# A change to a kernel

A Trainium2 kernel in raw Bass. Each change is traced through the code before it is run; then its result is given, and at the end why.

## The inputs

From the reference program:

~~~python
kernel_name = 'mk_hybrid_d1_jaxref_r8_1b7d6d'
~~~

The reference program's inputs, by name, type and shape:

~~~text
L0_attn_a_x: float32 [2, 1024, 128]
L0_attn_a_wq: float32 [128, 128]
L0_attn_a_wk: float32 [128, 128]
L0_attn_a_wv: float32 [128, 128]
L0_attn_b_norm_w: float32 [128]
L0_attn_b_in_proj_w: float32 [772, 128]
L0_attn_b_conv_w: float32 [512, 1, 4]
L0_attn_b_conv_b: float32 [512]
L0_attn_b_dt_bias: float32 [4]
L0_attn_b_A_log: float32 [4]
L0_attn_b_D: float32 [4]
L0_attn_b_gnorm_w: float32 [256]
L0_attn_b_out_proj_w: float32 [128, 256]
L0_ffn_router_w: float32 [8, 128]
L0_ffn_W1: float32 [8, 128, 512]
L0_ffn_b1: float32 [8, 512]
L0_ffn_W2: float32 [8, 512, 128]
L0_ffn_b2: float32 [8, 128]
~~~

## The kernel

This version passes the check below. Parts that the changes do not touch are left out, as marked.

~~~python
from contextlib import ExitStack
import concourse.bass as bass
from concourse import mybir
F32 = mybir.dt.float32
BF16 = mybir.dt.bfloat16
U32 = mybir.dt.uint32
ALU = mybir.AluOpType
ACT = mybir.ActivationFunctionType
AX = mybir.AxisListType
P = 128
BATCH, SEQ, D = 2, 1024, 128
TOK = BATCH * SEQ
TILES = TOK // P
BT = SEQ // P
HEADS, HD = 16, 8
UNITS = BATCH * HEADS
EPS = 1e-5
EXPERTS, FF = 8, 512
FT = FF // P
CAP = 320
CT = 3
SLOTS = (EXPERTS - 1) * CAP
ROWS = SLOTS + TOK
ROW = D + 1
FILL = 112
QUAD = 32
EARLY = 2
STEPS = 4 * TILES
RANK_RING = 6
INNER, STATE, TAPS = 256, 128, 4
SHEADS, SW = 4, 64
XC = INNER // P
CONV = XC + 2
PROJ = 2 * INNER + 2 * STATE + SHEADS
LAST = P - 1
TINY = 1e-9
PARTS = 3
SROWS = PARTS * PARTS * HD
KROWS = 96
ATT_SCALE = float(HD) ** -0.5
FINISH = 5
ROWS_OUT = 9
RING = 4
LOADS = PARTS + 1
HALF = 512
VCOL = 32
UCOL = HD + 1
PAIRS = UNITS // 2
def bass_hybrid(nc, t, out, stage=9):
    ctx = ExitStack()
    with ctx:
        def sb(name, shape, dt=F32):
            return ctx.enter_context(nc.sbuf_tensor(name, shape, dt))
        def pb(name, shape, dt=F32):
            return ctx.enter_context(nc.psum_tensor(name, shape, dt))
        def sem(name):
            return ctx.enter_context(nc.semaphore(name))
        def dram(name, shape, dt=F32):
            return nc.dram_tensor(name, shape, dt, kind="Internal").ap()
        qparts_dram = dram("qparts_dram", [UNITS, PARTS, HD, SEQ], BF16)
        kparts_dram = dram("kparts_dram", [UNITS, PARTS, HD, SEQ], BF16)
        sorted_dram = [dram(f"sorted_dram{f}", [ROWS, ROW]) for f in range(2)]
        y_dram = [dram(f"y_dram{f}", [TOK + SLOTS, D]) for f in range(2)]
        x = sb("x", [P, TILES, D])
        xn = sb("xn", [P, TILES, ROW])
        xnT = sb("xnT", [P, TOK])
        stats = sb("stats", [P, TILES, 6])
        meanvar = sb("meanvar", [P, TILES, 2])
        rstd = sb("rstd", [P, TILES])
        neghalf = sb("neghalf", [P, TILES])
        ident = sb("ident", [P, P])
        ident16 = sb("ident16", [P, P], BF16)
        w1 = sb("w1", [P, EXPERTS, FF])
        w2 = sb("w2", [P, EXPERTS, FT, D])
        b1T = sb("b1T", [P, EXPERTS * FT])
        b1rows = sb("b1rows", [EXPERTS * FT, P])
        b2 = sb("b2", [P, EXPERTS, D])
        router = sb("router", [EXPERTS, D])
        routerT = sb("routerT", [P, QUAD])
        left = sb("left", [P, EXPERTS])
        own_row = sb("own_row", [P, TILES])
        tri_tiny = sb("tri_tiny", [P, 7 * P])
        ones = sb("ones", [P, P])
        zeros = sb("zeros", [P, D])
        z_log = sb("z_log", [P, TILES, EXPERTS])
        e_log = sb("e_log", [P, TILES, EXPERTS])
        w_log = sb("w_log", [P, TILES, EXPERTS])
        onehot = sb("onehot", [P, TILES, EXPERTS], BF16)
        r8 = sb("r8", [P, 9, TILES])
        slot = sb("slot", [P, TILES], U32)
        win_rows = sb("win_rows", [P, 6, P])
        wdt_rows = sb("wdt_rows", [SHEADS, P])
        wout_rows = sb("wout_rows", [P, INNER])
        winT = sb("winT", [P, 6 * P])
        wdtT = sb("wdtT", [P, QUAD])
        woutT = sb("woutT", [P, XC, D])
        norm_w = sb("norm_w", [P, 1])
        gnorm_w = sb("gnorm_w", [P, XC])
        conv_w = sb("conv_w", [P, CONV, TAPS])
        conv_b = sb("conv_b", [P, CONV])
        d_col = sb("d_col", [P, XC])
        dt_bias = sb("dt_bias", [P, SHEADS])
        a_log = sb("a_log", [P, SHEADS])
        neg_a = sb("neg_a", [P, SHEADS])
        after = sb("after", [P, P])
        upto = sb("upto", [P, P])
        dt = sb("dt", [P, TILES, SHEADS])
        log_decay = sb("log_decay", [P, TILES, SHEADS])
        sp_tmp = sb("sp_tmp", [P, 6, TILES * SHEADS])
        rms = sb("rms", [P, TILES])
        ysum = sb("ysum", [P, TILES])
        scope = ExitStack()
        def sb(name, shape, dt=F32):
            return scope.enter_context(nc.sbuf_tensor(name, shape, dt))
        rot = sb("rot", [P, P])
        cosT = sb("cosT", [P, SEQ])
        sinT = sb("sinT", [P, SEQ])
        wqkv = sb("wqkv", [P, 3, P])
        wT = sb("wT", [P, 5, P])
        rope_a = sb("rope_a", [P, RING, HALF])
        rope_b = sb("rope_b", [P, RING, HALF])
        parts16 = sb("parts16", [P, 2, PARTS, TOK], BF16)
        values = sb("values", [P, UNITS, BT, HD])
        vstage = sb("vstage", [P, 2, BT, VCOL])
        qa = sb("qa", [P, 4, SEQ], BF16)
        ka = sb("ka", [P, 4, SEQ], BF16)
        negmax = sb("negmax", [P, 2, BT])
        maxrest = sb("maxrest", [P, 2, BT])
        maxparts = sb("maxparts", [P, PARTS, BT], BF16)
        maxrows = sb("maxrows", [PARTS * BT, 2, P], BF16)
        probs = sb("probs", [P, 4, SEQ])
        o_sb = sb("o_sb", [P, HALF])
        osum = sb("osum", [P, BT, 2 * UCOL])
        orec = sb("orec", [P, BT, 2])
        att = sb("att", [P, UNITS, BT, HD])
        scope.close()
        diag = sb("diag", [P, TILES, P])
        prow = sb("prow", [P, TOK])
        before = sb("before", [P, RANK_RING, HALF], BF16)
        hidden = sb("hidden", [P, 2, FT, HALF])
        y_sb = sb("y_sb", [P, 2, 4, D])
        sorted_x = sb("sorted_x", [P, EXPERTS, CT, ROW])
        dest = sb("dest", [P, EXPERTS, CT], U32)
        sortedT = sb("sortedT", [P, SLOTS])
        gathered = sb("gathered", [P, TILES, D])
        scope.close()
        before_conv = sb("before_conv", [P, CONV, BATCH, TAPS - 1 + SEQ])
# ... lines 148 to 290 left out
        def past(eng, semaphore, value):
            if not isinstance(value, int) or value > 0:
                eng.wait_ge(semaphore, value)
        def groups(eng, body):
            body(0, 0)
            with eng.Fori(1, UNITS // 4 - 1) as g:
                body(g, 1)
            body(UNITS // 4 - 1, 2)
        def hs(f, e, i):
            return (4 * FT + (EXPERTS - 1) * FT) * f + (i if e == 0 else 4 * FT + (e - 1) * FT + i)
# ... lines 301 to 305 left out
        def convolved(u):
            return u // (CONV * BATCH), u // CONV % BATCH, u % CONV
        def conv_out(u):
            h, b, c = convolved(u)
            return xbc[:, c, b * SEQ + h * HALF:b * SEQ + (h + 1) * HALF]
        def chunk_tile(i):
            return (i % 2) * BT + i // 2
        def tr_bank(k, i):
            return bank[(0 if k == 1 else 6) + i % 2]
        def acts(f):
            return (4 * FT + (EXPERTS - 1) * FT // 2) * f
        def part(n, k):
            b, side, h = (n - 1) // 4, (n - 1) // 2 % 2, (n - 1) % 2
            return parts16[:, side, k, b * SEQ + h * HALF:b * SEQ + (h + 1) * HALF]
        def ys(f, i):
            return (EXPERTS + 3) * f + i
# ... lines 322 to 375 left out
            def load(n, j):
                past(sp, s_sc, 16 * (n - 3))
                for a in range(PARTS):
                    src = qparts_dram[bass.ds(n, 1), a].to_broadcast([PARTS, HD, SEQ])
                    sp.dma_start(qa[a * PARTS * HD:(a + 1) * PARTS * HD, j % 4, :], src).then_inc(s_load[j % 4], 16)
                src = kparts_dram[bass.ds(n, 1)].rearrange("u c d n -> u (c d) n").to_broadcast([PARTS, PARTS * HD, SEQ])
                sp.dma_start(ka[0:SROWS, j % 4, :], src).then_inc(s_load[j % 4], 16)
            def max_rows_in(n, j):
                sp.wait_ge(s_mc, n + 1)
                for part in range(PARTS):
                    sp.dma_start(qa[KROWS + part:KROWS + part + 1, j % 4, :],
                                 maxrows[part * BT:(part + 1) * BT, j % 2, :]).then_inc(s_mrow, 16)
# ... lines 388 to 428 left out
            def sorted_rows(f):
                sp.wait_ge(s_scat, 16 * TILES * (f + 1))
                for e in range(1, EXPERTS):
                    r0 = (e - 1) * CAP
                    sp.dma_start(sorted_x[:, e, 0:2, :], sorted_dram[f][r0:r0 + 2 * P, :].rearrange("(m p) d -> p m d", p=P)).then_inc(s_srt[e], 16)
                    sp.dma_start(sorted_x[0:CAP - 2 * P, e, 2, :], sorted_dram[f][r0 + 2 * P:r0 + CAP, :]).then_inc(s_srt[e], 16)
# ... lines 435 to 445 left out
        def _(pool):
# ... lines 447 to 450 left out
            def rsqrt(k, src, batches=range(BATCH)):
                for b in batches:
                    pool.wait_ge(s_ln, 2 * k + b + 1)
                    tl = slice(b * BT, (b + 1) * BT)
                    pool.tensor_tensor(src[:, tl], src[:, tl], neghalf[:, tl], ALU.pow).then_inc(s_rstd, 1)
# ... lines 456 to 485 left out
            def weigh(p):
                pool.wait_ge(s_od, p + 1)
                pool.tensor_tensor(att[:, bass.ds(2 * p, 2), :, :],
                                   osum[:].rearrange("p t (u c) -> p u t c", u=2)[:, :, :, 0:HD],
                                   orec[:].rearrange("p t u -> p u t").unsqueeze(3).to_broadcast([P, 2, BT, HD]),
                                   ALU.mult).then_inc(s_at, 1)
# ... lines 492 to 497 left out
            def body(g, where):
                for j in range(4):
                    n = 4 * g + j
                    past(pool, s_pv, 4 * (4 * g + j - 1))
                    pool.tensor_tensor(vstage[:, j % 2, :, (j % 2) * UCOL:(j % 2) * UCOL + HD],
                                       values[:, bass.ds(4 * g + j, 1), :, :].rearrange("p u t d -> p (u t) d"),
                                       zeros[:, 0:BT * HD].rearrange("p (t d) -> p t d", t=BT), ALU.add).then_inc(s_vst, 1)
                    if j % 2 == 0 and (where > 0 or j > 0):
                        weigh(2 * g + j // 2 - 1)
                    if where < 2 or j < 2:
                        max_parts(n + 2, j)
                    if where == 2 and j == 2 and stage >= 1:
                        rsqrt(1, rstd, [0])
            groups(pool, body)
# ... lines 512 to 530 left out
            def state_space(k):
# ... lines 532 to 536 left out
                def segments(i):
                    T = chunk_tile(i)
                    if i == 0:
                        pool.wait_ge(m_dec, 1)
                    past(pool, m_df, i - 1)
                    pool.tensor_tensor(seg[:, i % 2, :, :], after[:].unsqueeze(1).to_broadcast([P, SHEADS, P]),
                                       log_decay[:, T, :].unsqueeze(2).to_broadcast([P, SHEADS, P]), ALU.mult).then_inc(m_ua, 1)
                thin = [P, SHEADS, SW]
                segments(0)
                for i in range(TILES + 3):
# ... lines 547 to 559 left out
                    if i >= 3:
                        T = chunk_tile(i - 3)
# ... lines 562 to 570 left out
        def _(dve):
            steps = [0]
            def link(ins):
                steps[0] += 1
                ins.then_inc(s_dve, 1)
                dve.wait_ge(s_dve, steps[0])
            def layernorm(b, k):
                for i in range(b * BT, (b + 1) * BT):
                    ins = dve.bn_stats(stats[:, i, :], x[:, i, :])
                link(ins)
                for i in range(b * BT, (b + 1) * BT):
                    ins = dve.bn_aggr(meanvar[:, i, :], stats[:, i, :])
                link(ins)
                tl = slice(b * BT, (b + 1) * BT)
                dve.tensor_scalar(rstd[:, tl], meanvar[:, tl, 1], EPS, None, ALU.add).then_inc(s_ln, 1)
            def normalise(b, k):
                dve.wait_ge(s_rstd, 2 * k + b + 1)
                for i in range(b * BT, (b + 1) * BT):
                    ins = dve.tensor_scalar(xn[:, i, 0:D], x[:, i, :], meanvar[:, i, 0:1], rstd[:, i:i + 1],
                                            ALU.subtract, ALU.mult)
                ins.then_inc(s_xn, 1)
# ... lines 592 to 594 left out
                dve.wait_ge(s_xin[b], 16)
                layernorm(b, 0)
                normalise(b, 0)
            def rope_products(n):
                pos = slice((n - 1) % 2 * HALF, ((n - 1) % 2 + 1) * HALF)
                dve.wait_ge(s_proj, n)
                past(dve, s_parts, n - RING)
                dve.tensor_tensor(rope_a[:, n % RING, :], bank[(2 * n) % 4], cosT[:, pos], ALU.mult)
                dve.tensor_tensor(rope_b[:, n % RING, :], bank[(2 * n + 1) % 4], sinT[:, pos], ALU.mult).then_inc(s_projc, 1)
            def second_rest(n):
                dve.wait_ge(s_p2, n)
                dve.tensor_tensor(rope_a[:, n % RING, :], rope_b[:, n % RING, :], part(n, 1), ALU.subtract).then_inc(s_r2, 1)
            dve.wait_ge(s_const, 32)
            for n in range(1, 8 + 3):
                if n <= 8:
                    rope_products(n)
                if n >= 3:
                    second_rest(n - 2)
                if n == 3:
                    dve.memset(ka[:].bitcast(F32), 0.0).then_inc(s_init, 1)
            def maxima(n, j, tiles):
                past(dve, s_pl, 4 * (n - 1) - 2)
                for i in tiles:
                    dve.wait_ge(s_ms, BT * n + i + 1)
                    dve.tensor_reduce(negmax[:, j % 2, i:i + 1], mbank[:, i % 2, :], AX.X, ALU.max,
                                      negate=True).then_inc(s_mx, 1)
            def finish(p):
                dve.wait_ge(s_ot, p + 1)
                past(dve, s_at, p)
                for qh in range(2):
                    src = bank[7].rearrange("p (b e q c) -> p b q c e", b=4, e=2, q=2)[:, :, qh, 0:2 * UCOL, :]
                    dve.tensor_reduce(osum[:, qh * 4:(qh + 1) * 4, :], src, AX.X, ALU.add).then_inc(s_oa, 1)
                dve.wait_ge(s_oa, 2 * p + 2)
                dve.reciprocal(orec[:], osum[:].rearrange("p t (u c) -> p t u c", u=2)[:, :, :, HD]).then_inc(s_od, 1)
            def residual(b):
                tl = slice(b * BT, (b + 1) * BT)
                dve.wait_ge(s_at, HEADS // 2 * (b + 1))
                link(dve.tensor_tensor(x[:, tl, :].rearrange("p t (h d) -> p t h d", h=HEADS),
                                       x[:, tl, :].rearrange("p t (h d) -> p t h d", h=HEADS),
                                       att[:, b * HEADS:(b + 1) * HEADS, :, :].rearrange("p h t d -> p t h d"), ALU.add))
            maxima(0, 0, range(BT))
            maxima(1, 1, range(BT))
            def body(g, where):
                for j in range(4):
                    n = 4 * g + j
                    ahead = where < 2 or j < 2
                    if ahead:
                        maxima(n + 2, j, range(FINISH))
                    if j % 2 == 0 and (where > 0 or j > 0):
                        finish(2 * g + j // 2 - 1)
                    if where == 2 and j == 0:
                        residual(0)
                    if where == 2 and j == 1 and stage >= 1:
                        layernorm(0, 1)
                    if where == 2 and j == 2 and stage >= 1:
                        normalise(0, 1)
                    if ahead:
                        maxima(n + 2, j, range(FINISH, BT))
            groups(dve, body)
            finish(PAIRS - 1)
            residual(1)
            def experts(f, k):
                if f == 0:
                    layernorm(1, k)
                    normalise(1, k)
                else:
                    for b in range(BATCH):
                        layernorm(b, k)
                    for b in range(BATCH):
                        normalise(b, k)
                top, total_e, prob, left_of, rank, chosen, place, base, elsewhere = (r8[:, i, :] for i in range(9))
                wide = [P, TILES, EXPERTS]
                dve.wait_ge(s_rt, f + 1)
                logits = bank[4].rearrange("p (c q e) -> p q c e", c=4, q=4)[:, :, :, 0:EXPERTS]
                link(dve.tensor_reduce(top.rearrange("p (q c) -> p q c", q=4), logits, AX.X, ALU.max))
                link_to(dve.tensor_tensor(z_log[:].rearrange("p (q c) e -> p q c e", q=4), logits,
                                          top.rearrange("p (q c) -> p q c", q=4).unsqueeze(3).to_broadcast([P, 4, 4, EXPERTS]),
                                          ALU.subtract), s_zl, f + 1)
                if f == 0:
                    dve.wait_ge(s_moew, 16 * 6)
                leftb = left[:].unsqueeze(1).to_broadcast(wide)
                link(dve.scalar_tensor_tensor(w_log[:], z_log[:], 0.0, leftb, ALU.is_equal, ALU.mult))
                dve.wait_ge(s_el, f + 1)
                dve.tensor_reduce(left_of, w_log[:], AX.X, ALU.max)
                link(dve.tensor_reduce(total_e, e_log[:], AX.X, ALU.add))
                link(dve.reciprocal(prob, total_e))
                for c in range(4):
                    dve.tensor_tensor(diag[:, 4 * c:4 * c + 4, :], ident[:].unsqueeze(1).to_broadcast([P, 4, P]),
                                      prob[:, 4 * c:4 * c + 4].unsqueeze(2).to_broadcast([P, 4, P]), ALU.mult).then_inc(s_dg, 1)
                dve.tensor_tensor(onehot[:], leftb, left_of.unsqueeze(2).to_broadcast(wide), ALU.is_equal).then_inc(s_oh, 1)
                dve.tensor_scalar(elsewhere, left_of, float(EXPERTS), None, ALU.is_lt)
                link(dve.scalar_tensor_tensor(base, left_of, -float(CAP), own_row[:], ALU.mult, ALU.subtract))
                link(dve.tensor_scalar(base, base, float(SLOTS), None, ALU.add))
                if f == 0:
                    dve.tensor_scalar(xn[:, :, D], own_row[:], -float(SLOTS), None, ALU.add)
                def slots(g):
                    tl = slice(4 * g, 4 * g + 4)
                    dve.wait_ge(s_rk, STEPS * f + TILES * (g + 1))
                    link(dve.tensor_tensor(w_log[:, tl, :], bank[g][:, 0:4 * EXPERTS].rearrange("p (t e) -> p t e", t=4),
                                           onehot[:, tl, :], ALU.mult))
                    link(dve.tensor_reduce(rank[:, tl], w_log[:, tl, :], AX.X, ALU.add))
                    dve.scalar_tensor_tensor(chosen[:, tl], rank[:, tl], float(CAP), elsewhere[:, tl], ALU.is_lt, ALU.mult)
                    link(dve.tensor_tensor(place[:, tl], rank[:, tl], base[:, tl], ALU.add))
                    link(dve.tensor_tensor(place[:, tl], place[:, tl], chosen[:, tl], ALU.mult))
                    dve.tensor_tensor(slot[:, tl], place[:, tl], own_row[:, tl], ALU.add).then_inc(s_slot, 1)
                for n in range(STEPS):
                    g, j = n // TILES, n % TILES
                    if j == 0:
                        dve.wait_ge(s_pwc, 4 * f + g + 1)
                    past(dve, s_rk, STEPS * f + max(0, n - RANK_RING + 1))
                    pj = prob[:, j:j + 1]
                    columns = prow[:, g * HALF:(g + 1) * HALF]
                    if j // 4 == g:
                        own = (3 - j % 4) * P
                        ins = dve.scalar_tensor_tensor(before[:, n % RANK_RING, :], columns, pj, tri_tiny[:, own:own + HALF], ALU.subtract, ALU.is_lt)
                    else:
                        ins = dve.tensor_scalar(before[:, n % RANK_RING, :], columns, pj, None, ALU.is_lt if g < j // 4 else ALU.is_le)
                    ins.then_inc(s_bf, 1)
                    if g > 0 and j == 3:
                        slots(g - 1)
                    if n in (30, 54):
                        y_out(f, n // 54)
                slots(3)
                y_out(f, 2)
                y_out(f, 3)
                for e in range(1, EXPERTS):
                    sorted_out(f, e)
                    if e > 1:
                        for i in (1, 3):
                            hidden_out(f, e - 1, i)
                    if e > 2:
                        y_out(f, 3 + e - 2)
                for i in (1, 3):
                    hidden_out(f, EXPERTS - 1, i)
                y_out(f, 3 + EXPERTS - 2)
                y_out(f, 3 + EXPERTS - 1)
            def sorted_out(f, e):
                dve.wait_ge(s_st, (EXPERTS - 1) * f + e)
                dve.tensor_copy(sortedT[:, (e - 1) * CAP:e * CAP], bank[(4, 7)[e % 2]][:, 0:CAP]).then_inc(s_stc, 1)
                dve.wait_ge(s_srt[e], 32 * (f + 1))
                dve.tensor_copy(dest[:, e, 0:2], sorted_x[:, e, 0:2, D])
                dve.tensor_copy(dest[0:CAP - 2 * P, e, 2:3], sorted_x[0:CAP - 2 * P, e, 2, D:ROW]).then_inc(s_dest, 1)
            def add_experts(f, groups_of_tiles):
                for g in groups_of_tiles:
                    dve.wait_ge(s_ga[g], 16 * (f + 1))
                    ins = dve.tensor_tensor(x[:, 4 * g:4 * g + 4, :], x[:, 4 * g:4 * g + 4, :],
                                            gathered[:, 4 * g:4 * g + 4, :], ALU.add)
                link(ins)
            def link_to(ins, semaphore, value):
                ins.then_inc(semaphore, 1)
                dve.wait_ge(semaphore, value)
            def hidden_out(f, e, i):
                h = hs(f, e, i)
                dve.wait_ge(s_h, h + 1)
                dve.wait_ge(s_y, ys(f, 3) if e == 1 else ys(f, 3 + e - 2) + 1)
                dve.tensor_scalar(hidden[:, e % 2, i, 0:CAP], bank[i][:, 0:CAP], b1T[:, e * FT + i:e * FT + i + 1], 0.0,
                                  ALU.add, ALU.max).then_inc(s_hv, 1)
            def y_out(f, i):
                yi = ys(f, i)
                dve.wait_ge(s_y, yi + 1)
                if yi >= 2:
                    dve.wait_ge(*after_store[yi - 2])
                if i < 4:
                    dve.tensor_tensor(y_sb[:, yi % 2, :, :], bank[6].rearrange("p (m d) -> p m d", m=4),
                                      b2[:, 0, :].unsqueeze(1).to_broadcast([P, 4, D]), ALU.add).then_inc(s_yc, 1)
                else:
                    e = i - 3
                    src = bank[5 + e % 2].rearrange("p (m d) -> p m d", m=4)
                    dve.tensor_tensor(y_sb[:, yi % 2, 0:2, :], src[:, 0:2, :],
                                      b2[:, e, :].unsqueeze(1).to_broadcast([P, 2, D]), ALU.add)
                    dve.tensor_tensor(y_sb[0:CAP - 2 * P, yi % 2, 2, :], src[0:CAP - 2 * P, 2, :],
                                      b2[0:CAP - 2 * P, e, :], ALU.add).then_inc(s_yc, 1)
            def softplus():
                v, e, z, z2, p, q = (sp_tmp[:, i, :] for i in range(6))
                by_head = "p (t h) -> p t h"
                dve.wait_ge(m_dt, 1)
                link(dve.tensor_tensor(v.rearrange("p (q c h) -> p q c h", q=4, c=4),
                                       bank[4].rearrange("p (c q h) -> p q c h", c=4, q=4)[:, :, :, 0:SHEADS],
                                       dt_bias[:].unsqueeze(1).unsqueeze(1).to_broadcast([P, 4, 4, SHEADS]), ALU.add))
                dve.scalar_tensor_tensor(q, v, -1.0, v, ALU.mult, ALU.min).then_inc(m_dt, 1)
                dve.wait_ge(m_de, 1)
                link(dve.tensor_scalar(z2, e, 2.0, None, ALU.add))
                link(dve.reciprocal(p, z2))
                link(dve.tensor_tensor(z, e, p, ALU.mult))
                link(dve.tensor_tensor(z2, z, z, ALU.mult))
                link(dve.tensor_scalar(p, z2, 1.0 / 17, None, ALU.mult))
                for n in range(15, 1, -2):
                    link(dve.scalar_tensor_tensor(p, p, 1.0 / n, z2, ALU.add, ALU.mult))
                link(dve.scalar_tensor_tensor(q, p, 1.0, z, ALU.add, ALU.mult))
                link(dve.tensor_scalar(q, q, 2.0, None, ALU.mult))
                link(dve.scalar_tensor_tensor(dt[:].rearrange("p t h -> p (t h)"), v, 0.0, q, ALU.max, ALU.add))
                dve.tensor_tensor(log_decay[:], dt[:], neg_a[:].unsqueeze(1).to_broadcast([P, TILES, SHEADS]),
                                  ALU.mult).then_inc(m_dec, 1)
            def state_space(k):
                for b in range(BATCH):
                    add_experts(0, [2 * b, 2 * b + 1])
                    layernorm(b, k)
                for b in range(BATCH):
                    tl = slice(b * BT, (b + 1) * BT)
                    dve.wait_ge(s_rstd, 2 * k + b + 1)
                    link(dve.tensor_tensor(rms[:, tl], meanvar[:, tl, 1], rstd[:, tl], ALU.mult))
                    link(dve.tensor_tensor(rms[:, tl], rms[:, tl], rstd[:, tl], ALU.mult))
                    dve.tensor_scalar(rms[:, tl], rms[:, tl], EPS, None, ALU.add).then_inc(s_ln, 1)
                for b in range(BATCH):
                    for i in range(b * BT, (b + 1) * BT):
                        ins = dve.tensor_scalar(xn[:, i, 0:D], x[:, i, :], meanvar[:, i, 0:1], rstd[:, i:i + 1],
                                                ALU.subtract, ALU.mult)
                    ins.then_inc(m_xn, 1)
                dve.wait_ge(s_nega, 1)
                link(dve.tensor_scalar(neg_a[:], neg_a[:], -1.0, None, ALU.mult))
                softplus()
                def convolve(u):
                    h, b, c = convolved(u)
                    dve.wait_ge(m_tap, u + 1)
                    for w in range(1, TAPS):
                        ins = dve.scalar_tensor_tensor(conv_out(u), before_conv[:, c, b, h * HALF + w:h * HALF + w + HALF],
                                                       conv_w[:, c, w:w + 1], conv_out(u), ALU.mult, ALU.add)
                        if w < TAPS - 1:
                            link(ins)
                    ins.then_inc(m_conv, 1)
                for u in range(CONV * BATCH):
                    convolve(u)
                def chunk_a(i):
                    T, r = chunk_tile(i), i % 2
                    wide = [P, SHEADS, P]
                    thin = [P, SHEADS, SW]
                    dve.wait_ge(m_g, i + 1)
                    dve.tensor_tensor(cb[:, r, :], bank[1][:, 0:P], upto[:], ALU.mult).then_inc(m_gm, 1)
                    dve.wait_ge(m_B, i + 1)
                    past(dve, m_y, i - 1)
                    past(dve, m_xdd, i - 1)
                    dve.tensor_tensor(xd[:, r, :, :], bank[0][:, 0:INNER].rearrange("p (h w) -> p h w", h=SHEADS),
                                      dt[:, T, :].unsqueeze(2).to_broadcast(thin), ALU.mult).then_inc(m_xd, 1)
                    dve.wait_ge(m_L, i + 1)
                    dve.wait_ge(m_gm, i + 1)
                    dve.tensor_tensor(mix[:, r, :, :], decay[:, r, :, :], cb[:, r, :].unsqueeze(1).to_broadcast(wide),
                                      ALU.mult).then_inc(m_M, 1)
                def state_output(i):
                    T, r = chunk_tile(i), i % 2
                    if i // 2 > 0:
                        dve.wait_ge(m_yo, i - 1)
                        dve.tensor_tensor(y_before[:, r, :, :], bank[1][:, P:P + INNER].rearrange("p (h w) -> p h w", h=SHEADS),
                                          grown[:, 0, T, :].unsqueeze(2).to_broadcast([P, SHEADS, SW]), ALU.mult).then_inc(m_yb, 1)
# ... lines 838 to 857 left out
                def chunk_c(i):
                    T = chunk_tile(i)
                    dve.wait_ge(m_o, i + 1)
                    dve.tensor_scalar(ysum[:, T:T + 1], bank[6 + i % 2][:, P:P + 1], 1.0 / INNER, EPS, ALU.mult,
                                      ALU.add).then_inc(m_ms, 1)
                def chunk_d(i):
                    T = chunk_tile(i)
                    dve.wait_ge(m_rs, i + 1)
                    if i == 0:
                        dve.wait_ge(m_res, 1)
                    dve.scalar_tensor_tensor(x[:, T, :], bank[6 + i % 2][:, 0:P], ysum[:, T:T + 1], x[:, T, :],
                                             ALU.mult, ALU.add).then_inc(m_fin, 1)
# ... lines 870 to 894 left out
        def _(act):
# ... lines 896 to 899 left out
            def transposed(k, groups_of_tiles=range(4)):
                for i in [4 * k + g for g in groups_of_tiles]:
                    act.wait_ge(s_tr, i + 1)
                    act.activation(xnT[:, (i % 4) * HALF:(i % 4 + 1) * HALF], tr_bank(k, i), ACT.Copy).then_inc(s_trc, 1)
# ... lines 904 to 922 left out
            def body(g, where):
                for j in range(4):
                    n = 4 * g + j
                    for i in range(16):
# ... lines 927 to 929 left out
                        act.activation(probs[:, (i // 2) % 4, (i % 2) * HALF:(i % 2 + 1) * HALF], bank[4 + i % 2],
                                       ACT.Exp, scale=ATT_SCALE).then_inc(s_pr, 1)
                        if i == 2 and j % 2 == 0 and (where > 0 or j > 0):
                            o_copy(2 * g + j // 2 - 1)
                        if i == ROWS_OUT and (where < 2 or j < 3):
                            rows_out(n + 1, j + 1)
            def rows_out(n, j):
                act.wait_ge(s_mt, n + 1)
                past(act, s_mrow, 16 * PARTS * (n - 1))
                act.activation(maxrows[:, j % 2, :], mtrans, ACT.Copy).then_inc(s_mc, 1)
            rows_out(0, 0)
            def o_copy(p):
                act.wait_ge(s_pv, 8 * (p + 1))
                past(act, s_ot, p)
                act.activation(o_sb[:], bank[6], ACT.Copy).then_inc(s_oc, 1)
            groups(act, body)
            o_copy(PAIRS - 1)
            def relu(f, e, i, cols, src, dst):
                h = hs(f, e, i)
                act.wait_ge(s_h, h + 1)
                act.activation(dst, src, ACT.Relu, bias=b1T[:, e * FT + (i % FT):e * FT + (i % FT) + 1]).then_inc(s_ha, 1)
            def experts(f, k):
# ... lines 952 to 960 left out
                for i in range(16):
                    g = i // FT
                    if i == EARLY:
                        for c in range(4):
                            act.wait_ge(s_pw, 4 * f + c + 1)
                            act.activation(prow[:, c * HALF:(c + 1) * HALF], bank[c], ACT.Copy).then_inc(s_pwc, 1)
                    if g >= 2 and i % FT == 0:
                        act.wait_ge(s_y, ys(f, g - 2) + 1)
                    relu(f, 0, i, HALF, bank[(5, 7)[i % 2]], hidden[:, g % 2, i % FT, :])
# ... lines 970 to 1002 left out
                def projected(n):
                    h, b, j = projections[n]
                    act.wait_ge(m_zx, n + 1)
                    src = bank[n % 4] if n < early else bank[3]
                    if j < CONV:
                        act.activation(before_conv[:, j, b, TAPS - 1 + h * HALF:TAPS - 1 + (h + 1) * HALF], src, ACT.Copy).then_inc(m_zc, 1)
                    else:
                        act.activation(gate[:, j - CONV, b * SEQ + h * HALF:b * SEQ + (h + 1) * HALF], src,
                                       ACT.Silu).then_inc(m_zc, 1)
                def first_tap(u):
                    h, b, c = convolved(u)
                    act.wait_ge(m_zc, early * h + u % (CONV * BATCH) + 1)
                    act.activation(conv_out(u), before_conv[:, c, b, h * HALF:h * HALF + HALF], ACT.Copy,
                                   scale=conv_w[:, c, 0:1]).then_inc(m_tap, 1)
                def activate(u):
                    c = convolved(u)[2]
                    act.wait_ge(m_conv, u + 1)
                    act.activation(conv_out(u), conv_out(u), ACT.Silu, bias=conv_b[:, c:c + 1]).then_inc(m_xbc, 1)
# ... lines 1021 to 1061 left out
        def _(pe):
# ... lines 1063 to 1067 left out
            def transpose_tiles(k, src, groups_of_tiles=range(4)):
                for i in groups_of_tiles:
                    pe.wait_ge(s_xn, 2 * k + i // 2 + 1)
                    past(pe, s_trc, 4 * k + i - 1)
                    for c in range(4):
                        ins = pe.transpose(tr_bank(k, i)[:, c * P:(c + 1) * P], src[:, 4 * i + c, 0:D], ident[:])
                    ins.then_inc(s_tr, 1)
            n = 0
            pe.wait_ge(s_wtc, 2)
            def values_of(i):
                past(pe, s_valc, i - 1)
                for k in range(4):
                    ins = pe.matmul(bank[4 + i % 2][:, k * P:(k + 1) * P], xnT[:, (4 * i + k) * P:(4 * i + k + 1) * P],
                                    wT[:, 2, :], start=True, stop=True)
                ins.then_inc(s_val, 1)
# ... lines 1083 to 1098 left out
            def max_scores(n, slot, i, load_turn):
                if i == 0:
                    pe.wait_ge(s_load[slot], LOADS * 16 * (load_turn + 1))
                past(pe, s_mx, BT * n + i - 1)
                for h in range(2):
                    ins = pe.matmul(bank[2 * (i % 2) + h], qa[0:KROWS, slot, i * P:(i + 1) * P],
                                    ka[0:KROWS, slot, h * HALF:(h + 1) * HALF], start=True, stop=True)
                ins.then_inc(s_ms, 1)
            def max_transpose(n, outputs):
                pe.wait_ge(s_mp, n + 1)
                past(pe, s_oa, 2 * outputs)
                pe.transpose(mtrans, maxparts[:].rearrange("p a t -> p (a t)"), ident16[:]).then_inc(s_mt, 1)
            def scores(n, slot, i):
                if i == 0:
                    pe.wait_ge(s_mrow, 16 * PARTS * (n + 1))
                past(pe, s_pr, 16 * n + i - 1)
                pe.matmul(bank[4 + i % 2], ka[0:KROWS + PARTS, slot, (i // 2) * P:(i // 2 + 1) * P],
                          qa[0:KROWS + PARTS, slot, (i % 2) * HALF:(i % 2 + 1) * HALF], start=True, stop=True).then_inc(s_sc, 1)
            def values_product(n, vslot, k, p=0):
                if k == 0:
                    pe.wait_ge(s_vst, n + 1)
                    if vslot == 0:
                        past(pe, s_oc, p)
                pe.wait_ge(s_pr, 16 * n + 4 * k + 4)
                for e in range(2):
                    for h in range(2):
                        q = VCOL * (2 * e + h)
                        ins = pe.matmul(bank[6][q:q + VCOL, :], vstage[:, vslot, 2 * k + e, :],
                                        probs[:, (2 * k + e) % 4, h * HALF:(h + 1) * HALF],
                                        start=(k == 0 and vslot == 0), stop=(k == 3 and vslot == 1))
                ins.then_inc(s_pv, 1)
            def out_transpose(p, maxima_out):
                pe.wait_ge(s_oc, p + 1)
                past(pe, s_oa, 2 * p)
                pe.wait_ge(s_mc, maxima_out)
                for k in range(4):
                    ins = pe.transpose(bank[7][:, k * P:(k + 1) * P], o_sb[:, k * P:(k + 1) * P], ident[:])
                ins.then_inc(s_ot, 1)
            for i in range(BT):
                max_scores(0, 0, i, 0)
            max_transpose(0, 0)
            for i in range(BT):
                max_scores(1, 1, i, 0)
            def body(g, where):
                for j in range(4):
                    n = 4 * g + j
                    ahead = where < 2 or j < 2
                    turn = g + (j + 2) // 4
                    for k in range(4):
                        scores(n, j, 4 * k)
                        scores(n, j, 4 * k + 1)
                        if k > 0:
                            values_product(n, j % 2, k - 1, 2 * g + j // 2)
                        elif where > 0 or j > 0:
                            values_product(n - 1, (j + 1) % 2, 3)
                        scores(n, j, 4 * k + 2)
                        scores(n, j, 4 * k + 3)
                        if ahead:
                            max_scores(n + 2, (j + 2) % 4, 2 * k, turn)
                            max_scores(n + 2, (j + 2) % 4, 2 * k + 1, turn)
                        if k == 1 and (where < 2 or j < 3):
                            max_transpose(n + 1, 2 * g + (j - 1) // 2)
                        if k == 2 and j % 2 == 0 and (where > 0 or j > 0):
                            out_transpose(2 * g + j // 2 - 1, n + 2)
            pe.wait_ge(s_ones, 1)
            groups(pe, body)
            values_product(UNITS - 1, 1, 3)
            out_transpose(PAIRS - 1, UNITS)
            def experts(f, k):
                if f == 0:
                    pe.wait_ge(s_moew, 16 * 6)
                    pe.transpose(bank[5][:, 0:EXPERTS], router[:], ident[0:EXPERTS, 0:EXPERTS])
                    pe.transpose(bank[5][:, P:P + EXPERTS * FT], b1rows[:], ident[0:EXPERTS * FT, 0:EXPERTS * FT]).then_inc(s_wt, 1)
                transpose_tiles(k, xn)
                pe.wait_ge(s_wtc, 3)
                for q in range(4):
                    pe.wait_ge(s_trc, 4 * k + q + 1)
                    ins = pe.matmul(bank[4][q * QUAD:(q + 1) * QUAD, :], routerT[:], xnT[:, q * HALF:(q + 1) * HALF],
                                    start=True, stop=True)
                ins.then_inc(s_lt, 1)
                pe.wait_ge(s_lc, f + 1)
                for c in range(4):
                    ins = pe.transpose(bank[4][:, c * P:(c + 1) * P], prow[:, c * P:(c + 1) * P], ident[:])
                ins.then_inc(s_rt, 1)
                pe.wait_ge(s_ew, 32 * EXPERTS)
                def dense_hidden(i):
                    h = hs(f, 0, i)
                    if i >= 2:
                        pe.wait_ge(s_ha, acts(f) + i - 1)
                    pe.matmul(bank[(5, 7)[i % 2]], w1[:, 0, (i % FT) * P:(i % FT + 1) * P],
                              xnT[:, (i // FT) * HALF:(i // FT + 1) * HALF], start=True, stop=True).then_inc(s_h, 1)
                def dense_out(i):
                    g = i // 4
                    pe.wait_ge(s_ha, acts(f) + 4 * g + 4)
                    if i % 4 == 0:
                        past(pe, s_yc, ys(f, g))
                    for c in range(FT):
                        ins = pe.matmul(bank[6][:, (i % 4) * D:(i % 4 + 1) * D],
                                        hidden[:, g % 2, c, (i % 4) * P:(i % 4 + 1) * P], w2[:, 0, c, :],
                                        start=(c == 0), stop=(c == FT - 1))
                    if i % 4 == 3:
                        ins.then_inc(s_y, 1)
                dense = ([(dense_hidden, i) for i in range(2 * FT)] + [(dense_out, i) for i in range(4)] +
                         [(dense_hidden, i) for i in range(2 * FT, 3 * FT)] + [(dense_out, i) for i in range(4, 8)] +
                         [(dense_hidden, i) for i in range(3 * FT, 4 * FT)] + [(dense_out, i) for i in range(8, 16)])
                for step, i in dense[:EARLY]:
                    step(i)
                for c in range(4):
                    pe.wait_ge(s_dg, 4 * f + c + 1)
                    pe.matmul(bank[c], ones[:], diag[:, 4 * c:4 * c + 4, :].rearrange("p t n -> p (t n)"),
                              start=True, stop=True).then_inc(s_pw, 1)
                pe.wait_ge(s_oh, f + 1)
                for n in range(STEPS):
                    g, j = n // TILES, n % TILES
                    if j == 0:
                        pe.wait_ge(s_pwc, 4 * f + g + 1)
                    pe.wait_ge(s_bf, STEPS * f + n + 1)
                    for i in range(4):
                        ins = pe.matmul(bank[g][:, i * EXPERTS:(i + 1) * EXPERTS], before[:, n % RANK_RING, i * P:(i + 1) * P],
                                        onehot[:, j, :], start=(j == 0 and i == 0), stop=(j == TILES - 1),
                                        skip_group_check=True)
                    ins.then_inc(s_rk, 1)
                    if n % 3 == 3 - 1 and EARLY + n // 3 < 32:
                        step, i = dense[EARLY + n // 3]
                        step(i)
                for step, i in dense[EARLY + STEPS // 3:]:
                    step(i)
                def sorted_in(e):
                    pe.wait_ge(s_srt[e], 32 * (f + 1))
                    if e == 1:
                        pe.wait_ge(s_ha, acts(f) + 16)
                    elif e > 2:
                        pe.wait_ge(s_stc, (EXPERTS - 1) * f + e - 2)
                    for m in range(CT):
                        n = min(P, CAP - m * P)
                        ins = pe.transpose(bank[(4, 7)[e % 2]][:, m * P:m * P + n], sorted_x[0:n, e, m, 0:D], ident[0:n, 0:n])
                    ins.then_inc(s_st, 1)
                def sparse_hidden(e):
                    pe.wait_ge(s_stc, (EXPERTS - 1) * f + e)
                    if e == 1:
                        pe.wait_ge(s_slot, 4 * f + 4)
                    for i in range(FT):
                        if e > 1:
                            if i % 2 == 0:
                                pe.wait_ge(s_ha, acts(f) + 16 + 2 * (e - 2) + i // 2 + 1)
                            else:
                                pe.wait_ge(s_hv, 2 * (EXPERTS - 1) * f + 2 * (e - 2) + i // 2 + 1)
                        pe.matmul(bank[i][:, 0:CAP], w1[:, e, i * P:(i + 1) * P], sortedT[:, (e - 1) * CAP:e * CAP],
                                  start=True, stop=True).then_inc(s_h, 1)
                def sparse_out(e):
                    pe.wait_ge(s_ha, acts(f) + 16 + 2 * e)
                    pe.wait_ge(s_hv, 2 * (EXPERTS - 1) * f + 2 * e)
                    pe.wait_ge(s_yc, ys(f, 3 + e - 2) + 1 if e > 1 else ys(f, 3) + 1)
                    for m in range(CT):
                        n = min(P, CAP - m * P)
                        for c in range(FT):
                            ins = pe.matmul(bank[5 + e % 2][0:n, m * D:(m + 1) * D], hidden[:, e % 2, c, m * P:m * P + n],
                                            w2[:, e, c, :], start=(c == 0), stop=(c == FT - 1))
                    ins.then_inc(s_y, 1)
                sorted_in(1)
                sorted_in(2)
                sparse_hidden(1)
                for e in range(1, EXPERTS):
                    if e < EXPERTS - 1:
                        sparse_hidden(e + 1)
                    if e < EXPERTS - 2:
                        sorted_in(e + 2)
                    sparse_out(e)
            def state_space(kt):
                pe.wait_ge(m_w, 16 * 15)
                for c in range(6):
                    ins = pe.transpose(bank[c // 4][:, (c % 4) * P:(c % 4 + 1) * P], win_rows[:, c, :], ident[:])
                    if c == 3:
                        ins.then_inc(m_wt, 1)
                pe.transpose(bank[1][:, 2 * P:2 * P + SHEADS], wdt_rows[:], ident[0:SHEADS, 0:SHEADS]).then_inc(m_wt, 1)
                for c in range(XC):
                    ins = pe.transpose(bank[2][:, c * P:(c + 1) * P], wout_rows[:, c * P:(c + 1) * P], ident[:])
                ins.then_inc(m_wt, 1)
                transpose_tiles(kt, un)
                pe.wait_ge(m_wc, 5)
                for q in range(4):
                    pe.wait_ge(s_trc, 4 * kt + q + 1)
                    ins = pe.matmul(bank[4][q * QUAD:(q + 1) * QUAD, :], wdtT[:], xnT[:, q * HALF:(q + 1) * HALF],
                                    start=True, stop=True)
                ins.then_inc(m_lt, 1)
                def project(n):
                    h, b, j = projections[n]
                    c = XC + j if j < CONV else j - CONV
                    past(pe, m_zc, n - 3 if n < early else n)
                    pe.matmul(bank[n % 4] if n < early else bank[3], winT[:, c * P:(c + 1) * P],
                              xnT[:, b * SEQ + h * HALF:b * SEQ + (h + 1) * HALF], start=True, stop=True).then_inc(m_zx, 1)
                for n in range(2):
                    project(n)
                pe.wait_ge(m_lc, 1)
                for c in range(4):
                    ins = pe.transpose(bank[4][:, c * P:(c + 1) * P], dtT[:, c * P:(c + 1) * P], ident[:])
                ins.then_inc(m_dt, 1)
                for n in range(2, early):
                    project(n)
                pe.wait_ge(m_dec, 1)
                decays = log_decay[:].rearrange("p t h -> p (t h)")
                pe.matmul(bank[7][:, 0:TILES * SHEADS], upto[:], decays, start=True, stop=True)
                pe.matmul(bank[7][:, TILES * SHEADS:2 * TILES * SHEADS], ones[:], decays, start=True, stop=True).then_inc(m_bc, 1)
                pe.wait_ge(m_zc, early)
                def chunk_a(i):
                    T, b, c = chunk_tile(i), i % 2, i // 2
                    cols = slice(T * P, (T + 1) * P)
                    past(pe, m_xd, i)
                    past(pe, m_B, i)
                    pe.wait_ge(m_xbc, CONV * (b + 1) if c < BT // 2 else CONV * (BATCH + b + 1))
                    for ct in range(XC + 1):
                        ins = pe.transpose(bank[0][:, ct * P:(ct + 1) * P], xbc[:, ct, cols], ident[:])
                    ins.then_inc(m_tp, 1)
                    pe.wait_ge(m_ua, i + 1)
                    past(pe, m_L, i)
                    for h in range(SHEADS):
                        ins = pe.matmul(bank[2][:, h * P:(h + 1) * P], seg[:, i % 2, h, :], upto[:], start=True, stop=True)
                    ins.then_inc(m_df, 1)
                    past(pe, m_gm, i)
                    past(pe, m_yb, i - 2)
                    pe.matmul(bank[1][:, 0:P], xbc[:, XC, cols], xbc[:, XC + 1, cols], start=True, stop=True).then_inc(m_g, 1)
                def before_chunk(i):
                    T, b, c = chunk_tile(i), i % 2, i // 2
                    cols = slice(T * P, (T + 1) * P)
                    if c > 0:
                        pe.wait_ge(m_gm, i + 1)
                        pe.wait_ge(m_st, i - 1)
                        pe.matmul(bank[1][:, P:P + INNER], xbc[:, XC + 1, cols],
                                  state[:, b, c % 2, :, :].rearrange("p h w -> p (h w)"), start=True, stop=True).then_inc(m_yo, 1)
                def chunk_b(i):
                    r, b, c = i % 2, i % 2, i // 2
                    pe.wait_ge(m_M, i + 1)
                    pe.wait_ge(m_xd, i + 1)
                    past(pe, m_u, i)
                    for h in range(SHEADS):
                        dst = bank[4][(h % 2) * SW:(h % 2 + 1) * SW, (h // 2) * P:(h // 2 + 1) * P]
                        ins = pe.matmul(dst, xd[:, r, h, :], mix[:, r, h, :], start=(h < 2), stop=(c == 0), skip_group_check=True)
                    if c > 0:
                        pe.wait_ge(m_yb, i - 1)
                        for ct in range(XC):
                            ins = pe.matmul(bank[4][:, ct * P:(ct + 1) * P], y_before[:, r, 2 * ct:2 * ct + 2, :].rearrange("p h w -> p (h w)"),
                                            ident[:], start=False, stop=True, skip_group_check=True)
                    ins.then_inc(m_y, 1)
                    pe.wait_ge(m_B, i + 1)
                    pe.wait_ge(m_xdd, i + 1)
                    past(pe, m_st, i)
                    pe.matmul(bank[5][:, 0:INNER], b_tok[:, r, :], xdd[:, r, :, :].rearrange("p h w -> p (h w)"),
                              start=True, stop=True).then_inc(m_s, 1)
                def chunk_c(i):
                    r = i % 2
                    pe.wait_ge(m_sq, i + 1)
                    past(pe, m_fin, i - 1)
                    for c in range(XC):
                        pe.matmul(bank[6 + r][:, P:2 * P], ysq[:, i % 3, c, :], ones[:], start=(c == 0), stop=(c == XC - 1))
                    for c in range(XC):
                        ins = pe.matmul(bank[6 + r][:, 0:P], yg[:, i % 3, c, :], woutT[:, c, :], start=(c == 0), stop=(c == XC - 1))
                    ins.then_inc(m_o, 1)
# ... lines 1356 to 1374 left out
def shape_constants():
# ... lines 1376 to 1386 left out
    c["left"] = np.tile(EXPERTS - np.arange(EXPERTS, dtype=np.float32), (P, 1))
# ... lines 1388 to 1396 left out
_INS = ['L0_attn_a_x', 'L0_attn_a_wq', 'L0_attn_a_wk', 'L0_attn_a_wv', 'L0_attn_b_norm_w', 'L0_attn_b_in_proj_w',
# ... lines 1398 to 1400 left out
def kernel(**inputs):
# ... lines 1402 to 1407 left out
    for name, a in [(n, inputs[n]) for n in _INS] + list(shape_constants().items()):
        a = _np.ascontiguousarray(a)
        arrays[f"in_{name}_dram"] = a
        tensors[name] = nc.dram_tensor(f"in_{name}_dram", a.shape, _mybir.dt.from_np(a.dtype), kind="ExternalInput").ap()
    out = nc.dram_tensor("out_0_dram", (BATCH, SEQ, D), _mybir.dt.float32, kind="ExternalOutput").ap()
# ... lines 1413 to 1416 left out
~~~

## The check

Each version is built for the chip and then run in the instruction-level simulator with its race detector on. The run must end, and the outputs must be finite and agree with the reference within bounds. A version can fail by a data race, a semaphore race, a deadlock, NaN or inf, wrong values, a read of memory that it has not written, or a refusal by the build. The simulator fills memory that was never written with NaN and refuses most reads of bytes that still belong to an earlier tile. The race detector takes semaphore waits and drains, with what follows from them, as order. Queue order serves between TensorE's matmuls and transposes, except in the row-tile case below; on another engine it does not order a compute instruction's write after an earlier compute instruction's read, whatever the distance. It also counts as data races, when nothing orders them, two engines on one PSUM bank and 32-partition quadrant, reads included; two matmuls from different row tiles of one tiling mode into one bank and quadrant; and two Pool instructions in which different Q7 cores both read or both write the same 16 partitions, the cores being counted from each operand's start partition. A wait on an engine's compute instruction covers its earlier compute instructions. Most reads of SBUF or PSUM bytes last written under another tensor's name are refused, padding included.

## Change 1, to the kernel above

~~~diff
--- before.py
+++ after.py
@@ -712,8 +712,8 @@
                     ins.then_inc(s_bf, 1)
                     if g > 0 and j == 3:
                         slots(g - 1)
-                    if n in (30, 54):
-                        y_out(f, n // 54)
+                    if n in (21, 37):
+                        y_out(f, n // 37)
                 slots(3)
                 y_out(f, 2)
                 y_out(f, 3)
@@ -1218,10 +1218,10 @@
                                         onehot[:, j, :], start=(j == 0 and i == 0), stop=(j == TILES - 1),
                                         skip_group_check=True)
                     ins.then_inc(s_rk, 1)
-                    if n % 3 == 3 - 1 and EARLY + n // 3 < 32:
-                        step, i = dense[EARLY + n // 3]
+                    if n % 2 == 2 - 1 and EARLY + n // 2 < 32:
+                        step, i = dense[EARLY + n // 2]
                         step(i)
-                for step, i in dense[EARLY + STEPS // 3:]:
+                for step, i in dense[EARLY + STEPS // 2:]:
                     step(i)
                 def sorted_in(e):
                     pe.wait_ge(s_srt[e], 32 * (f + 1))
~~~

### Trace

1. The diff, in order.
   - Vector hunk, rank loop of `experts`: `y_out(f, 0)` and `y_out(f, 1)` move from steps 30 and 54 to 21 and 37. They touch bank 6, `y_sb`, `s_y` and `s_yc`.
   - Tensor hunk, rank loop: one `dense` entry per two steps instead of per three. This touches banks 5, 6 and 7, `hidden`, `s_ha`, `s_h`, `s_y` and `s_yc`.
   - Tensor tail: the slice starts at `EARLY + STEPS // 2`.

2. Contents of `dense` (32 entries): 0-7 are hidden 0-7; 8-11 are out 0-3; 12-15 are hidden 8-11; 16-19 are out 4-7; 20-23 are hidden 12-15; 24-31 are out 8-15. `dense[:2]` runs early.
   Is every entry still run once? Step n=1 runs entry 2, n=3 runs entry 3, n=31 runs entry 17, and n=59 runs entry 31. At n=61 the index is 32, which `< 32` rejects. The tail slice starts at 34 and is empty. Each entry is issued exactly once, so coverage holds.

3. Moved `y_out(f, 0)`, with f=0. It waits `s_y` for `ys(0,0)+1 = 1`, which out 3 (entry 11) raises after tensor step n=19. That step needs `s_bf` at 20, and Vector has issued `before` 0 to 21 by then. Entry 11 needs `s_ha` at 4, from relus 0-3, whose hiddens are entries 0-3. No cycle arises, and the `s_y` wait orders the read of bank 6 after the four output products.

4. Moved `y_out(f, 1)`. It waits `s_y` at 2, raised by out 7 (entry 19) after n=35, which needs `s_bf` at 36. Vector is past `before` 37. `n // 37` gives 0 for 21 and 1 for 37, so the arguments are right. `yi` is 0 or 1 for f=0, so no store wait applies here.

5. Could the relus stall the denser schedule? `relu` 8 waits `s_y` at 1 (n=19) and hidden 8 is entry 12, at n=21. `relu` 12 waits `s_y` at 2 (n=35) and hidden 12 is entry 20, at n=37. Hidden 10, entry 14, waits `s_ha` at 9, which is relu 8. The producers all precede their consumers.

6. Bank 6 reuse: `dense_out` has `if i % 4 == 0:` then `past(pe, s_yc, ys(f, g))`, so each group of four outputs waits for evacuation of the previous group.
   - Out 4, entry 16, n=29: `s_yc` at 1, from `y_out` 0 at Vector step 21. Met.
   - Out 8, entry 24, n=45: `s_yc` at 2, from `y_out` 1 at Vector step 37. Met.
   - Out 12, entry 28, n=53 (53 // 2 = 26, 2 + 26 = 28): `s_yc` at `ys(0,3) = 3`.

7. Who raises `s_yc` to 3? The third increment belongs to `y_out(f, 2)`, printed after `slots(3)`, hence after the whole 64-step Vector loop. Can Vector finish that loop while the tensor queue stands at n=53?
   Vector waits `past(dve, s_rk, STEPS * f + max(0, n - RANK_RING + 1))`, which is n-5. The tensor queue has incremented `s_rk` at step 53, so it reaches 54. Vector step 59 needs 54 and passes. Step 60 needs 55, which tensor step 54 would raise.
   `slots(2)` at n=51 needs 48, so it does not block earlier. Vector then holds at step 60.

8. Does another increment help? In the printed lines `s_yc` is incremented only in `y_out`; for f=0 two calls have run. The tensor wait for 3 stands in front of tensor step 54, Vector's wait for 55 stands in front of `y_out(f, 2)`, and each needs the other. The ring of six `before` buffers gives too little lead: Vector would have to complete all steps through 63, which needs `s_rk` at 58, and then `slots(3)`, which needs `STEPS * f + 64`.

9. How did the earlier spacing avoid this? With three steps per entry, n=62 ran entry 22 as the last in the loop, so entry 28 fell in the tail after step 63. There `s_rk` had already reached 64. The new spacing brings entry 28 inside the loop while `y_out(f, 2)` stays outside it.

10. Is anything met earlier? The new interleaving uses banks 5, 6 and 7 beside the rank banks 0-3. The hidden banks are guarded by `s_ha`, bank 6 by `s_yc` and `s_y`. The Trainium skill's page on PSUM asks for ordering per bank and quadrant between engines, and these waits supply it up to n=53. Parts of `experts` on Scalar are left out; no verdict rests on them, as the blocked pair is entirely in printed lines.

11. Weighing: the moved Vector calls satisfy outs 4 and 8 but nothing satisfies out 12 inside the loop. The circular wait between tensor n=53 and Vector n=60 exists on every schedule in the first `experts` pass, so a deadlock is the forecast.

Verdict before the run: it deadlocks (chance of passing: 2 in 100).

### Result

The version deadlocked.

~~~text
DeadlockException: Deadlock detected!
simulate(): machine quiescent with 51 timeline(s) still parked — deadlock:
  core 0 I-1861: parked on SemWait { wait: SyncWait { sync_type: semaphore, id: 162, ant_name: Some("s_rk"), wait_mode: sem_ge_imm, wait_value: Some(55), wait_reg: None }, receive_overhead_ns: 7 }
  core 0 I-310: parked on SemWait { wait: SyncWait { sync_type: semaphore, id: 164, ant_name: Some("s_scat"), wait_mode: sem_ge_imm, wait_value: Some(256), wait_reg: None }, receive_overhead_ns: 0 }
  core 0 I-3815: parked on SemWait { wait: SyncWait { sync_type: semaphore, id: 176, ant_name: Some("s_h"), wait_mode: sem_ge_imm, wait_value: Some(17), wait_reg: None }, receive_overhead_ns: 8 }
[cut]
~~~

## Trying a fix

Steps 6 to 8 found this fault: `s_rk` at 55 is Vector step 60's wait, while entry 28 at n=53 needs `s_yc` at 3. Entries 28 to 31 must follow the rank loop. Moving `y_out(f, 2)` inward instead would rest on `after_store[0]`, whose issue order is left out.

~~~diff
--- before.py
+++ after.py
@@ -1219,8 +1219,8 @@
                                         skip_group_check=True)
                     ins.then_inc(s_rk, 1)
-                    if n % 2 == 2 - 1 and EARLY + n // 2 < 32:
+                    if n % 2 == 2 - 1 and EARLY + n // 2 < 28:
                         step, i = dense[EARLY + n // 2]
                         step(i)
-                for step, i in dense[EARLY + STEPS // 2:]:
+                for step, i in dense[28:]:
                     step(i)
                 def sorted_in(e):
~~~

Entries 2 to 27 run at odd steps up to n=51, and 28 to 31 after step 63, so each still runs once. Tensor can then raise `s_rk` to 64, Vector passes `slots(3)`, and `y_out(f, 2)` finds `s_y` at 3 and releases output 12. The denser spacing and both moved calls stay. The remaining risk is a left-out dependency on the earlier evacuations, likely small since every bank and buffer wait is unchanged. Chance of passing: 93 in 100.

The patched version passed the check.

The run confirms that entries 2 to 27 inside the rank loop and 28 to 31 after it let the program end with right values; it was not run on a chip. "Entries 28 to 31 must follow the rank loop" holds only while `y_out(f, 2)` stays after `slots(3)`, and even then is slightly too strict: they need only stand behind the increment of `s_rk` at n=63, which `slots(3)` waits for. The patch cures the fault. It gives up the overlap of outs 12 to 15 with the rank loop and keeps both moved calls, which no run tested alone.

## Why change 1 failed

A wait on one queue must not need an increment that the other queue can issue only after an increment that stands behind that wait. `past(pe, s_yc, ys(f, g))`, the ring wait on `s_rk` and the wait of `slots(3)` for `s_rk` at 64 set this rule here; the tail's place after the rank loop kept it before the change.

A chip would hang as well: the waits are real semaphore waits, and the Trainium skill's page on debugging hangs lists unsatisfiable semaphore waits as a cause.

The trace in hindsight. The forecast was right, and steps 7 and 8 decided it; both hold. The recount agrees: entry 11 at n=19, entry 19 at n=35, entry 24 at n=45, entry 28 at n=53, and last in-loop entry 22 at n=62 in the kernel before the change. Step 10 mentions left-out Scalar lines but rests nothing on them. The first result settles that Vector gets past the two moved evacuations, and the patched version, which keeps them at 21 and 37, passed.

To carry over. When work on one queue is interleaved more densely into a loop shared with another queue, list each inserted wait's increment and check that the other queue reaches it within the lead its ring of buffers allows, here six steps, and past its other waits on the first queue, here those in `slots` and `y_out`.
